# A change to a kernel

A Trainium2 kernel in raw Bass. Each change is traced through the code before it is run; then its result is given, and at the end why.

## The inputs

From the reference program:

~~~python
kernel_name = 'mk_xattn_ffn_d1_seqx_r2_9add9e'
~~~

The reference program's inputs, by name, type and shape:

~~~text
x: float32 [8, 512, 1024]
ctx_2048: float32 [8, 512, 1024]
L0_xattn_time_decay: float32 [1024]
L0_xattn_time_first: float32 [1024]
L0_ffn_Wg: float32 [1024, 4]
L0_ffn_bg: float32 [4]
L0_ffn_W1: float32 [4, 1024, 4096]
L0_ffn_W2: float32 [4, 4096, 1024]
~~~

## The kernel

This version passes the check below. Parts that the changes do not touch are left out, as marked.

~~~python
from contextlib import ExitStack
import concourse.bass as bass
from concourse import mybir
P = 128
F32 = mybir.dt.float32
F32R = mybir.dt.float32r
BF16 = mybir.dt.bfloat16
U32 = mybir.dt.uint32
ALU = mybir.AluOpType
ACT = mybir.ActivationFunctionType
AX_X = mybir.AxisListType.X
LN_EPS = 1e-5
EXP_LN_TABLE = 6
TOPK = 2
def at_least(engine, semaphore, value):
    if isinstance(value, int) and value <= 0:
        return
    engine.wait_ge(semaphore, value)
def token_mixing(nc, x, v, time_decay, time_first, w_gate, b_gate, out, z_dram, logits, ident):
    B, T, C = x.shape
    TT = T // P
    CC = C // P
    E = w_gate.shape[1]
    HALF = 512
    XB = 3
    NOW = 3
    RING = 4
# ... lines 28 to 31 left out
    with ExitStack() as ctx:
        def sb(name, shape, dt=F32):
            return ctx.enter_context(nc.sbuf_tensor(name, shape, dt))
        def ps(name, shape, dt=F32):
            return ctx.enter_context(nc.psum_tensor(name, shape, dt))
        def sem(name):
            return ctx.enter_context(nc.semaphore(name))
# ... lines 39 to 47 left out
        z_t = sb("z_t", [P, 2, CC, P])
        wg_sb = sb("wg_sb", [P, CC, E])
        bg_sb = sb("bg_sb", [P, E])
        td_sb = sb("td_sb", [P, CC])
        tf_sb = sb("tf_sb", [P, CC])
        decay = sb("decay", [P, CC])
        scale_a = sb("scale_a", [P, CC])
        scale_b = sb("scale_b", [P, CC])
        eps = sb("eps", [P, 1])
        two = sb("two", [P, 1])
        bn = sb("bn", [P, 2, TT, 2, 6])
        mv = sb("mv", [P, 2, TT, 2])
        ln_tmp = sb("ln_tmp", [P, 2, 4, TT])
        rstd = sb("rstd", [P, 2, TT])
        shift = sb("shift", [P, 2, TT])
        ps_dn = ps("ps_dn", [P, 2, 2, T])
        ps_y = ps("ps_y", [P, 2, HALF])
        ps_z = ps("ps_z", [P, HALF])
        ps_lg = ps("ps_lg", [P, HALF])
        x_in = [[sem(f"x_in{buf}_{t}") for t in range(TT)] for buf in range(XB)]
        v_in = [[sem(f"v_in{par}_{t}") for t in range(TT)] for par in range(2)]
        x1_out = sem("x1_out")
        z_out = sem("z_out")
        par_in = sem("par_in")
        eps_set = sem("eps_set")
        clipped = sem("clipped")
        dec_exp = sem("dec_exp")
        params_ready = sem("params_ready")
        ident_zero = sem("ident_zero")
        ident_ready = sem("ident_ready")
        bn_done = [sem("bn_in_done"), sem("bn_out_done")]
        mv_ready = [sem("mv_in_ready"), sem("mv_out_ready")]
        log_done = [sem("log_in_done"), sem("log_out_done")]
        seed_ready = [sem("seed_in_ready"), sem("seed_out_ready")]
        refine = sem("refine")
        ln_ready = [sem("ln_in_ready"), sem("ln_out_ready")]
        ek_ready = sem("ek_ready")
        ekv_ready = sem("ekv_ready")
        first_ekv = sem("first_ekv")
# ... lines 87 to 96 left out
        x1_ready = sem("x1_ready")
        z_ready = sem("z_ready")
        zt_ready = sem("zt_ready")
        zt_copied = sem("zt_copied")
        lg_done = sem("lg_done")
# ... lines 102 to 104 left out
        IN, OUT = 0, 1
        def z_buffer(b):
            return ek[:, (B - 1) % 2] if b == B - 1 else z_sb[:]
        def wide(k):
            return x_sb[0:E, B % XB, 0, k * T:(k + 1) * T]
        block = ctx.enter_context(nc.Block())
        @block.sync
        def _(sp):
            with nc.allow_non_contiguous_dma(reason="per-channel parameters, a few KB"):
                sp.dma_start(td_sb[:], time_decay.rearrange("(c p) -> p c", p=P)).then_inc(par_in, 16)
                sp.dma_start(tf_sb[:], time_first.rearrange("(c p) -> p c", p=P)).then_inc(par_in, 16)
            sp.dma_start(wg_sb[:], w_gate.rearrange("(c p) e -> p c e", p=P)).then_inc(par_in, 16)
            sp.dma_start(bg_sb[:], b_gate.unsqueeze(0).to_broadcast([P, E])).then_inc(par_in, 16)
            def load_x(b):
                for t in range(TT):
                    at_least(sp, x1_ready, 2 * TT * (b - XB) + TT + t + 1)
                    sp.dma_start(x_sb[:, b % XB, t], x_dram[b, :, t]).then_inc(x_in[b % XB][t], 16)
            def load_v(b):
                at_least(sp, dn_t_ready, CC * (b - 1))
                for t in range(TT):
                    sp.dma_start(v_sb[:, b % 2, t], v_dram[b, :, t]).then_inc(v_in[b % 2][t], 16)
            def store_x1(b):
                sp.wait_ge(x1_ready, 2 * TT * (b + 1))
                sp.dma_start(out_dram[b], x1_sb[:]).then_inc(x1_out, 16)
            def store_z(b):
                sp.wait_ge(z_ready, TT * (b + 1))
                sp.dma_start(z_out_dram[b], z_buffer(b)).then_inc(z_out, 16)
            load_x(0)
            load_v(0)
            load_x(1)
            for b in range(B):
                if b + 1 < B:
                    load_v(b + 1)
                if b + 2 < B:
                    load_x(b + 2)
                if b:
                    store_x1(b - 1)
                    store_z(b - 1)
            store_x1(B - 1)
            store_z(B - 1)
            sp.wait_ge(x1_out, 16 * B)
            sp.wait_ge(z_out, 16 * B)
        @block.gpsimd
        def _(pool):
            nc.gpsimd.memset(ident[:], 0.0).then_inc(ident_zero, 1)
            pool.wait_ge(ident_zero, 1)
            nc.gpsimd.affine_select(out=ident[:], in_=ident[:], compare_op=ALU.not_equal, fill=1.0, base=0,
                                    pattern=[[-1, P]], channel_multiplier=1).then_inc(ident_ready, 1)
            def weigh_values(b, t):
                pool.wait_ge(ek_ready, TT * b + t + 1)
                pool.wait_ge(v_in[b % 2][t], 16 * (b // 2 + 1))
                nc.gpsimd.tensor_tensor(v_sb[:, b % 2, t], ek[:, b % 2, t], v_sb[:, b % 2, t],
                                        ALU.mult).then_inc(ekv_ready, 1)
            def quotient(b, c):
                pool.wait_ge(recip_ready, CC * b + c + 1)
                nc.gpsimd.tensor_tensor(dn[:, c % RING], dn[:, c % RING],
                                        recip[:, c % 2].unsqueeze(1).to_broadcast([P, 2, T]),
                                        ALU.mult).then_inc(quot_ready, 1)
            def correct(b, c):
                at_least(pool, yt_ready, 2 * TT * (b - 1) + TT * (c // TT + 1))
                pool.wait_ge(factor_ready, CC * b + c + 1)
                nc.gpsimd.tensor_tensor(y_sb[:, c], dn[:, c % RING, 0], dn[:, c % RING, 1],
                                        ALU.mult).then_inc(y_ready, 1)
            for t in range(TT // 2):
                weigh_values(0, t)
            for b in range(B):
                weigh_after = {3: 0, 4: 1, 5: 2, 6: 3} if b == 0 else {0: 0, 2: 1, 4: 2, 6: 3}
                for c in range(CC):
                    quotient(b, c)
                    if b + 1 < B and c in weigh_after:
                        weigh_values(b + 1, weigh_after[c])
                    correct(b, c)
        @block.scalar
        def _(act):
            nc.scalar.add_instruction(mybir.InstLoadActFuncSet(
                act_func_set_id=EXP_LN_TABLE, name=nc.get_next_instruction_name(),
                engine=mybir.EngineType.Activation))
            act.wait_ge(par_in, 64)
            nc.scalar.activation(decay[:], td_sb[:], ACT.Exp).then_inc(dec_exp, 1)
            act.wait_ge(clipped, 2)
            nc.scalar.activation(scale_a[:], scale_a[:], ACT.Exp, scale=-1.0)
            nc.scalar.activation(scale_b[:], scale_b[:], ACT.Exp)
            act.wait_ge(dec_exp, 1)
            nc.scalar.activation(decay[:], decay[:], ACT.Exp, scale=-1.0).then_inc(params_ready, 1)
            act.wait_ge(eps_set, 2)
            def seed(side, b):
                act.wait_ge(mv_ready[side], b + 1)
                nc.scalar.activation(ln_tmp[:, side, 0], mv[:, side, :, 1], ACT.Ln,
                                     bias=eps[:, 0:1]).then_inc(log_done[side], 1)
                act.wait_ge(log_done[side], b + 1)
                nc.scalar.activation(ln_tmp[:, side, 1], ln_tmp[:, side, 0], ACT.Exp,
                                     scale=-0.5).then_inc(seed_ready[side], 1)
            def exp_k(b, t):
                if t == 0:
                    act.wait_ge(ln_ready[IN], b + 1)
                    at_least(act, dn_t_ready, CC * (b - 1))
                nc.scalar.activation(ek[:, b % 2, t], x_sb[:, b % XB, t], ACT.Exp, bias=shift[:, IN, t:t + 1],
                                     scale=rstd[:, IN, t:t + 1]).then_inc(ek_ready, 1)
            def reciprocal(b, c):
                n = CC * b + c
                act.wait_ge(dn_ready, n + 1)
                at_least(act, quot_ready, n - 1)
                nc.scalar.activation(recip[:, c % 2], dn[:, c % RING, 0], ACT.Ln).then_inc(ln_den, 1)
                act.wait_ge(ln_den, n + 1)
                nc.scalar.activation(recip[:, c % 2], recip[:, c % 2], ACT.Exp, scale=-1.0).then_inc(recip_ready, 1)
            def factor(b, c):
                n = CC * b + c
                act.wait_ge(quot_ready, n + 1)
                nc.scalar.activation(dn[:, c % RING, 0], dn[:, c % RING, 0], ACT.Identity, bias=two[:, 0:1],
                                     scale=-1.0).then_inc(factor_ready, 1)
            def copy_z_t(b, i):
                t, h = i // 2, i % 2
                act.wait_ge(zt_ready, CC * b + i + 1)
                at_least(act, lg_done, TT * b + t - 1)
                nc.scalar.copy(z_t[:, t % 2, 4 * h:4 * h + 4].rearrange("p c n -> p (c n)"),
                               ps_z[:]).then_inc(zt_copied, 1)
            def scaled_now(b, c):
                n = CC * b + c
                act.wait_ge(dn_t_ready, n + 1)
                at_least(act, dn_ready, n - NOW + 1)
                nc.scalar.activation(now[:, n % NOW], ps_dn[:, c % 2], ACT.Copy,
                                     scale=scale_b[:, c:c + 1]).then_inc(now_ready, 1)
            def normalise(b, t):
                if t == 0:
                    act.wait_ge(ln_ready[OUT], b + 1)
                    if b != B - 1:
                        at_least(act, z_out, 16 * b)
                        at_least(act, zt_ready, CC * b)
                nc.scalar.activation(z_buffer(b)[:, t], x1_sb[:, t], ACT.Identity, bias=shift[:, OUT, t:t + 1],
                                     scale=rstd[:, OUT, t:t + 1]).then_inc(z_ready, 1)
            def batch(b):
                for c in range(CC):
                    before = (b, c - 1) if c else (b - 1, CC - 1)
                    after = (b, c + 1) if c + 1 < CC else (b + 1, 0)
                    if before[0] >= 0:
                        reciprocal(*before)
                    if c == 4 and b:
                        seed(OUT, b - 1)
                    if c == 6 and b + 2 < B:
                        seed(IN, b + 2)
                    if b == 0 and c == 3:
                        seed(IN, 1)
                    if after[0] < B:
                        scaled_now(*after)
                    if b == 0:
                        if 3 <= c <= 6:
                            exp_k(1, c - 3)
                    elif c < TT and b + 1 < B:
                        exp_k(b + 1, c)
                    if c in (5, 6) and b:
                        normalise(b - 1, 2 * (c - 5))
                    if before[0] >= 0:
                        factor(*before)
                    if c in (5, 6) and b:
                        normalise(b - 1, 2 * (c - 5) + 1)
                    if c in (6, 7) and b and b != B - 1:
                        copy_z_t(b - 1, c - 6)
                    if c <= 5 and b >= 2:
                        copy_z_t(b - 2, c + 2)
            seed(IN, 0)
            for t in range(TT):
                exp_k(0, t)
            scaled_now(0, 0)
            for b in range(B):
                batch(b)
            reciprocal(B - 1, CC - 1)
            factor(B - 1, CC - 1)
            def copy_wide(k):
                act.wait_ge(lg_done, TT * (B - 1 + k))
                nc.scalar.copy(wide(k), ps_dn[0:E, 0, k]).then_inc(wide_copied, 1)
            for i in range(4):
                copy_z_t(B - 2, i)
            seed(OUT, B - 1)
            for t in range(TT):
                copy_z_t(B - 2, 4 + t)
                normalise(B - 1, t)
            for i in range(CC):
                copy_z_t(B - 1, i)
                if i == 1:
                    copy_wide(0)
            copy_wide(1)
        @block.vector
        def _(dve):
            nc.vector.memset(eps[:], LN_EPS).then_inc(eps_set, 1)
            nc.vector.memset(two[:], 2.0).then_inc(eps_set, 1)
            dve.wait_ge(par_in, 64)
            nc.vector.tensor_scalar(scale_a[:], tf_sb[:], 0.0, None, ALU.max).then_inc(clipped, 1)
            nc.vector.tensor_scalar(scale_b[:], tf_sb[:], 0.0, None, ALU.min).then_inc(clipped, 1)
            refined_so_far = [0]
            def stats_of(side, src, t, h):
                nc.vector.bn_stats(bn[:, side, t, h], src[:, t, h * HALF:(h + 1) * HALF]).then_inc(bn_done[side], 1)
            def input_stats(b, h):
                for t in range(TT):
                    if h == 0:
                        dve.wait_ge(x_in[b % XB][t], 16 * (b // XB + 1))
                    stats_of(IN, x_sb[:, b % XB], t, h)
            def aggregate(side, b):
                dve.wait_ge(bn_done[side], 2 * TT * (b + 1))
                for t in range(TT):
                    last = nc.vector.bn_aggr(mv[:, side, t], bn[:, side, t].rearrange("p h s -> p (h s)"))
                last.then_inc(mv_ready[side], 1)
            def refined(side, b):
                base = refined_so_far[0]
                refined_so_far[0] += 3
                s0, sq, fix = (ln_tmp[:, side, k] for k in (1, 2, 3))
                dve.wait_ge(seed_ready[side], b + 1)
                nc.vector.scalar_tensor_tensor(sq, s0, -0.5, s0, ALU.mult, ALU.mult).then_inc(refine, 1)
                dve.wait_ge(refine, base + 1)
                nc.vector.scalar_tensor_tensor(fix, mv[:, side, :, 1], LN_EPS, sq, ALU.add,
                                               ALU.mult).then_inc(refine, 1)
                dve.wait_ge(refine, base + 2)
                at_least(dve, (ek_ready, z_ready)[side], TT * b)
                nc.vector.scalar_tensor_tensor(rstd[:, side], fix, 1.5, s0, ALU.add, ALU.mult).then_inc(refine, 1)
                dve.wait_ge(refine, base + 3)
                nc.vector.scalar_tensor_tensor(shift[:, side], mv[:, side, :, 0], -1.0, rstd[:, side],
                                               ALU.mult, ALU.mult).then_inc(ln_ready[side], 1)
            def scan(b, c):
                n = CC * b + c
                dve.wait_ge(now_ready, n + 1)
                for k in range(2):
                    part = ps_dn[:, c % 2, k]
                    nc.vector.tensor_tensor_scan(part, decay[:, c:c + 1].to_broadcast([P, T]), part,
                                                 0.0, ALU.mult, ALU.add).then_inc(scan_done, 1)
            def combine(b, c):
                n = CC * b + c
                dve.wait_ge(scan_done, 2 * n + 2)
                at_least(dve, y_ready, n - RING + 1)
                nc.vector.tensor_copy(dn[:, c % RING, :, 0:1], ps_dn[:, c % 2, :, 0:1])
                nc.vector.scalar_tensor_tensor(dn[:, c % RING, :, 1:T], ps_dn[:, c % 2, :, 0:T - 1],
                                               scale_a[:, c:c + 1], now[:, n % NOW, :, 1:T], ALU.mult,
                                               ALU.add).then_inc(dn_ready, 1)
            def residual(b, h, t):
                i = TT * h + t
                cols = slice(h * HALF, (h + 1) * HALF)
                if i == 0:
                    at_least(dve, x1_out, 16 * b)
                if h == 0:
                    at_least(dve, z_ready, TT * (b - 1) + t + 1)
                dve.wait_ge(yt_ready, 2 * TT * b + i + 1)
                nc.vector.tensor_tensor(x1_sb[:, t, cols], x_sb[:, b % XB, t, cols], ps_y[:, i % 2],
                                        ALU.add).then_inc(x1_ready, 1)
            def output_stats(b, h):
                for t in range(TT):
                    dve.wait_ge(x1_ready, 2 * TT * b + TT * h + t + 1)
                    stats_of(OUT, x1_sb, t, h)
            def chunk(b, c):
                scan(b, c)
                combine(b, c)
            def batch(b):
                chunk(b, 0)
                if b:
                    output_stats(b - 1, 0)
                chunk(b, 1)
                if b:
                    residual(b - 1, 1, 0)
                    residual(b - 1, 1, 1)
                else:
                    input_stats(1, 0)
                chunk(b, 2)
                if b:
                    residual(b - 1, 1, 2)
                    residual(b - 1, 1, 3)
                else:
                    input_stats(1, 1)
                    aggregate(IN, 1)
                scan(b, 3)
                if b == 0:
                    refined(IN, 1)
                combine(b, 3)
                if b:
                    output_stats(b - 1, 1)
                    aggregate(OUT, b - 1)
                scan(b, 4)
                if b:
                    refined(OUT, b - 1)
                combine(b, 4)
                if b + 2 < B:
                    input_stats(b + 2, 0)
                chunk(b, 5)
                if b + 2 < B:
                    input_stats(b + 2, 1)
                    aggregate(IN, b + 2)
                scan(b, 6)
                if b + 2 < B:
                    refined(IN, b + 2)
                combine(b, 6)
                residual(b, 0, 0)
                residual(b, 0, 1)
                chunk(b, 7)
                residual(b, 0, 2)
                residual(b, 0, 3)
            input_stats(0, 0)
            input_stats(0, 1)
            aggregate(IN, 0)
            refined(IN, 0)
            for t in range(TT // 2, TT):
                dve.wait_ge(ek_ready, t + 1)
                dve.wait_ge(v_in[0][t], 16)
                nc.vector.tensor_tensor(v_sb[:, 0, t], ek[:, 0, t], v_sb[:, 0, t], ALU.mult).then_inc(first_ekv, 1)
            dve.wait_ge(params_ready, 1)
            for b in range(B):
                batch(b)
            output_stats(B - 1, 0)
            for t in range(TT):
                residual(B - 1, 1, t)
            output_stats(B - 1, 1)
            aggregate(OUT, B - 1)
            refined(OUT, B - 1)
            dve.wait_ge(router_done, 2)
            nc.vector.tensor_tensor(logits[:], ps_lg[:, 0:TT * B * E].rearrange("p (n e) -> p e n", e=E),
                                    bg_sb[:].unsqueeze(2).to_broadcast([P, E, TT * B]), ALU.add).then_inc(logits_out, 1)
            dve.wait_ge(logits_out, 1)
        @block.tensor
        def _(pe):
            pe.wait_ge(ident_ready, 1)
            pe.wait_ge(par_in, 64)
            def transpose_z(b, i):
                t, h = i // 2, i % 2
                pe.wait_ge(z_ready, TT * b + t + 1)
                at_least(pe, zt_copied, CC * b + i)
                for c in range(4):
                    last = nc.tensor.transpose(ps_z[:, c * P:(c + 1) * P],
                                               z_buffer(b)[:, t, (4 * h + c) * P:(4 * h + c + 1) * P], ident[:])
                last.then_inc(zt_ready, 1)
            def route(b, t):
                col = E * (TT * b + t)
                for h in range(2):
                    pe.wait_ge(zt_copied, CC * b + 2 * t + h + 1)
                    for c in range(4 * h, 4 * h + 4):
                        last = nc.tensor.matmul(ps_lg[:, col:col + E], z_t[:, t % 2, c], wg_sb[:, c],
                                                start=(c == 0), stop=(c == CC - 1))
                last.then_inc(lg_done, 1)
            def transpose_chunk(b, c):
                n = CC * b + c
                at_least(pe, dn_ready, n - 1)
                if c == 0:
                    pe.wait_ge(ek_ready, TT * (b + 1))
                for k, src in enumerate((ek, v_sb)):
                    if k == 1 and c == 0:
                        pe.wait_ge(ekv_ready, TT * b + TT // 2)
                        if b == 0:
                            pe.wait_ge(first_ekv, TT // 2)
                    for t in range(TT):
                        last = nc.tensor.transpose(ps_dn[:, c % 2, k, t * P:(t + 1) * P],
                                                   src[:, b % 2, t, c * P:(c + 1) * P], ident[:])
                last.then_inc(dn_t_ready, 1)
            def transpose_y(b, h, t):
                i = TT * h + t
                pe.wait_ge(y_ready, CC * b + CC // 2 * (h + 1))
                at_least(pe, x1_ready, 2 * TT * b + i - 1)
                for c in range(4):
                    last = nc.tensor.transpose(ps_y[:, i % 2, c * P:(c + 1) * P],
                                               y_sb[:, 4 * h + c, t * P:(t + 1) * P], ident[:])
                last.then_inc(yt_ready, 1)
            def batch(b):
                for c in range(CC):
                    if c + 1 < CC:
                        transpose_chunk(b, c + 1)
                    elif b + 1 < B:
                        transpose_chunk(b + 1, 0)
                    if b:
                        if c == 0:
                            transpose_y(b - 1, 1, 0)
                            transpose_y(b - 1, 1, 1)
                        if c == 1:
                            transpose_y(b - 1, 1, 2)
                            transpose_y(b - 1, 1, 3)
                    if c == 5:
                        transpose_y(b, 0, 0)
                        transpose_y(b, 0, 1)
                    if c == 6:
                        transpose_y(b, 0, 2)
                        transpose_y(b, 0, 3)
                    if c in (6, 7) and b and b != B - 1:
                        transpose_z(b - 1, c - 6)
                    if c <= 5 and b >= 2:
                        transpose_z(b - 2, c + 2)
                        if c % 2 == 0:
                            route(b - 2, c // 2)
                        if c == 5:
                            route(b - 2, TT - 1)
            transpose_chunk(0, 0)
            for b in range(B):
                batch(b)
            def route_wide(b, t):
                k = b - (B - 2)
                pe.wait_ge(zt_copied, CC * b + 2 * t + 2)
                for c in range(CC):
                    last = nc.tensor.matmul(ps_dn[0:E, 0, k, t * P:(t + 1) * P], wg_sb[:, c], z_t[:, t % 2, c],
                                            start=(c == 0), stop=(c == CC - 1))
                last.then_inc(lg_done, 1)
            def logits_back(k):
                pe.wait_ge(wide_copied, k + 1)
                for t in range(TT):
                    col = E * (TT * (B - 2 + k) + t)
                    last = nc.tensor.transpose(ps_lg[:, col:col + E], wide(k)[:, t * P:(t + 1) * P],
                                               ident[0:E, 0:E])
                last.then_inc(router_done, 1)
# ... lines 503 to 519 left out
def feed_forward(nc, w1, w2, z_dram, out_rows, logits, ident):
    E, D, H = w1.shape
    N = z_dram.shape[0]
    NT = N // P
    CAP = N // E
    ST = CAP // P
    KD = D // P
    HALF = 512
    DH = D // HALF
    BLOCKS = 2
    GROUPS = H // (P * BLOCKS)
    NB = GROUPS * BLOCKS
    TILES = ST * DH
    BITS = 3
    DIGIT = 1 << BITS
    ROUNDS = 30 // BITS
    LIMBS = 5
    w1_v = w1.rearrange("e (k p) (g n) -> e g p k n", p=P, n=P * BLOCKS)
    w2_v = w2.rearrange("e (g b p) n -> e g p b n", p=P, b=BLOCKS)
    with ExitStack() as ctx:
        def sb(name, shape, dt=F32, stack=ctx):
            return stack.enter_context(nc.sbuf_tensor(name, shape, dt))
        def ps(name, shape, dt=F32):
            return ctx.enter_context(nc.psum_tensor(name, shape, dt))
        def sem(name):
            return ctx.enter_context(nc.semaphore(name))
# ... lines 546 to 588 left out
        before = sb("before", [P, P], BF16, scratch)
# ... lines 590 to 594 left out
        ps_h = ps("ps_h", [P, 2, CAP])
        ps_y = ps("ps_y2", [P, 2, HALF])
        ps_x = ps("ps_x", [P, 2, HALF])
        w1_in, w2_in = sem("w1_in"), sem("w2_in")
        w1_hi_done, w1_lo_done = sem("w1_hi_done"), sem("w1_lo_done")
        w2_hi_done, w2_lo_done = sem("w2_hi_done"), sem("w2_lo_done")
        step = sem("step")
        const_done = sem("const_done")
        score_ready = sem("score_ready")
# ... lines 604 to 626 left out
        def over_groups(engine, body):
            body(0, 0)
            body(1, 1)
            with engine.Fori(2, GROUPS - 2, 2) as i:
                body(i, 0)
                body(i + 1, 1)
            body(GROUPS - 2, 0)
            body(GROUPS - 1, 1)
        def first_rows(s):
            assert CAP == D and ST == 4 * BLOCKS
            part = (h_hi, h_lo)[s // 4]
            return part[:, s // 2 % 2, s % 2].bitcast(F32)
        def x_bank(e, s, h):
            if isinstance(e, int) and e == 0 and s % 2:
                return ps_h[:, 0, h * HALF:(h + 1) * HALF]
            return ps_x[:, h]
        def hot_operands(e):
            return (iota_f[:].unsqueeze(1).to_broadcast([P, NT, P]),
                    slot_f[:, 0, e].unsqueeze(2).to_broadcast([P, NT, P]))
        block = ctx.enter_context(nc.Block())
        @block.sync
        def _(sp):
            def load(e, g):
                done = NB * e + BLOCKS * g
                at_least(sp, w1_hi_done, done)
                at_least(sp, w1_lo_done, done)
                sp.dma_start(w1_raw[:], w1_v[e, g]).then_inc(w1_in, 16)
                at_least(sp, w2_hi_done, done)
                at_least(sp, w2_lo_done, done)
                sp.dma_start(w2_raw[:], w2_v[e, g]).then_inc(w2_in, 16)
            load(0, 0)
            with sp.Fori(1, GROUPS) as g:
                load(0, g)
            with sp.Fori(1, E) as e:
                with sp.Fori(0, GROUPS) as g:
                    load(e, g)
        @block.gpsimd
        def _(pool):
            nc.gpsimd.iota(iota_u[:], [[1, P]], base=0, channel_multiplier=0).then_inc(const_done, 1)
            nc.gpsimd.iota(part_u[:], [[1, 1]], base=0, channel_multiplier=1).then_inc(const_done, 1)
            nc.gpsimd.iota(digits[:], [[1, DIGIT]], base=0, channel_multiplier=0).then_inc(const_done, 1)
            nc.gpsimd.memset(ones[:], 1.0).then_inc(const_done, 1)
            pool.wait_ge(const_done, 4)
            nc.gpsimd.affine_select(out=before[:], in_=ones[:], compare_op=ALU.is_gt, fill=0.0, base=0,
                                    pattern=[[1, P]], channel_multiplier=-1).then_inc(const_done, 1)
            pool.wait_ge(const_done, 5)
            nc.gpsimd.tensor_copy(iota_f[:], iota_u[:])
            pool.wait_ge(score_ready, 1)
            nc.gpsimd.tensor_copy(limbs[:, 0], score[:]).then_inc(limb_step, 1)
            pool.wait_ge(limb_step, 1)
            nc.gpsimd.tensor_tensor(rest[:, 0], score[:], limbs[:, 0], ALU.subtract).then_inc(limb_step, 1)
            pool.wait_ge(limb_step, 2)
            nc.gpsimd.tensor_copy(limbs[:, 1], rest[:, 0]).then_inc(limb_step, 1)
            pool.wait_ge(limb_step, 3)
            nc.gpsimd.tensor_tensor(rest[:, 1], rest[:, 0], limbs[:, 1], ALU.subtract).then_inc(limb_step, 1)
            pool.wait_ge(limb_step, 4)
            nc.gpsimd.tensor_copy(limbs[:, 2], rest[:, 1]).then_inc(limb_step, 1)
            def gather(e, s):
                n = ST * e + s
                at_least(pool, x_t_ready, 2 * (n - 1))
                nc.gpsimd.indirect_dma_start(
                    x_raw[:, s % 2], None, z_dram,
                    bass.IndirectOffsetOnAxis(ap=index[:, e, s:s + 1], axis=0)).then_inc(x_raw_in[s % 2], 16)
            def scatter(e, s):
                pool.wait_ge(y_added, 2 + TILES * (GROUPS * e + GROUPS - 1) + DH * (s + 1))
                nc.gpsimd.indirect_dma_start(
                    out_rows, bass.IndirectOffsetOnAxis(ap=index[:, e, s:s + 1], axis=0),
                    acc[:, s], None, compute_op=ALU.add).then_inc(scattered, 16)
            pool.wait_ge(index_ready, 1)
            for s in range(ST):
                nc.gpsimd.indirect_dma_start(
                    first_rows(s), None, z_dram,
                    bass.IndirectOffsetOnAxis(ap=index[:, 0, s:s + 1], axis=0)).then_inc(first_in[s], 16)
            pool.wait_ge(index_ready, E)
            for e in range(E):
                at_least(pool, scattered, 16 * ST * e)
                pool.sem_inc(acc_free, 1)
                if e + 1 < E:
                    gather(e + 1, 0)
                    gather(e + 1, 1)
                for s in range(ST):
                    if e + 1 < E and s + 2 < ST:
                        gather(e + 1, s + 2)
                    scatter(e, s)
            pool.wait_ge(scattered, 16 * ST * E)
        @block.scalar
        def _(act):
            def split_w1(n, b):
                act.wait_ge(w1_in, 8 * (n - b) + 16)
                at_least(act, h_mm_done, n)
                nc.scalar.copy(w1_hi[:, b], w1_raw[:, :, b * P:(b + 1) * P]).then_inc(w1_hi_done, 1)
            def split_w2(n, b, par):
                act.wait_ge(w2_in, 8 * (n - b) + 16)
                nc.scalar.copy(w2_hi[:, par, b], w2_raw[:, b]).then_inc(w2_hi_done, 1)
            def split_x(e, s):
                for h in range(2):
                    act.wait_ge(x_t_ready, 2 * ST * e + 2 * s + h + 1)
                    nc.scalar.copy(x_hi[:, 4 * h:4 * h + 4, s * P:(s + 1) * P],
                                   x_bank(e, s, h).rearrange("p (k n) -> p k n", n=P)).then_inc(x_hi_done, 1)
            def expert(e):
                last_expert = isinstance(e, int) and e == E - 1
                def group(g, par):
                    for b in range(BLOCKS):
                        n = NB * e + BLOCKS * g + b
                        if not (last_expert and isinstance(g, int) and g == GROUPS - 1 and b == BLOCKS - 1):
                            split_w1(n + 1, 1 - b)
                        act.wait_ge(h_mm_done, n + 2)
                        act.wait_ge(h_lo_done, n + 1)
                        nc.scalar.activation(h_sb[:], ps_h[:, b], ACT.Gelu).then_inc(gelu_done, 1)
                        split_w2(n, b, par)
                        act.wait_ge(gelu_done, n + 1)
                        nc.scalar.copy(h_hi[:, par, b], h_sb[:]).then_inc(h_hi_done, 1)
                over_groups(act, group)
            act.wait_ge(exp_in, 1)
            nc.scalar.activation(expd[:], t0[:], ACT.Exp).then_inc(expd_ready, 1)
            split_w1(0, 0)
            for s in range(ST):
                split_x(0, s)
            def expert_and_next(e):
                expert(e)
                for s in range(ST):
                    split_x(e + 1, s)
            expert_and_next(0)
            with act.Fori(1, E - 1) as e:
                expert_and_next(e)
            expert(E - 1)
        @block.vector
        def _(dve):
            made = [0]
            def then(instruction):
                made[0] += 1
                instruction.then_inc(step, 1)
                dve.wait_ge(step, made[0])
            def tt(o, a, b, op):
                return nc.vector.tensor_tensor(o, a, b, op)
# ... lines 762 to 791 left out
            SEARCH = 5
            base = made[0]
            cut_f, cand_f = cut[:].bitcast(F32), cand[:].bitcast(F32)
            with dve.Fori(0, ROUNDS) as i:
                done = base + SEARCH * i
                dve.wait_ge(step, done)
                tt(cand[:], cut[:].unsqueeze(2).to_broadcast([P, E, DIGIT]),
                   digits[:].unsqueeze(1).to_broadcast([P, E, DIGIT]), ALU.bitwise_or).then_inc(step, 1)
                dve.wait_ge(step, done + 1)
                tt(over[:], score[:].unsqueeze(2).to_broadcast([P, E, DIGIT - 1, NT]),
                   cand_f[:, :, 1:].unsqueeze(3).to_broadcast([P, E, DIGIT - 1, NT]), ALU.is_ge).then_inc(step, 1)
                dve.wait_ge(step, done + 2)
                with nc.allow_low_precision(reason="counts up to 32 are exact in bfloat16"):
                    nc.vector.tensor_reduce(counts[:], over[:], AX_X, ALU.add).then_inc(counts_ready, 1)
                nc.vector.tensor_scalar(digits[:], digits[:], BITS, None, ALU.logical_shift_right).then_inc(step, 1)
                dve.wait_ge(step, done + 3)
                dve.wait_ge(counted, i + 1)
                nc.vector.scalar_tensor_tensor(
                    cand_f[:, :, 1:], ps_x[:, 0, 0:E * (DIGIT - 1)].rearrange("p (e d) -> p e d", e=E),
                    float(CAP) - 0.5, cand_f[:, :, 1:], ALU.is_ge, ALU.mult).then_inc(step, 1)
                dve.wait_ge(step, done + 4)
                nc.vector.tensor_reduce(cut_f, cand_f, AX_X, ALU.max).then_inc(step, 1)
            made[0] = base + SEARCH * ROUNDS
            dve.wait_ge(step, made[0])
            cut_b = cut_f.unsqueeze(2).to_broadcast([P, E, NT])
            tt(masks[:, 0], score[:], cut_b, ALU.is_gt)
            then(tt(masks[:, 1], score[:], cut_b, ALU.is_equal))
            nc.vector.engine_nop().then_inc(masks_ready, 1)
            EN = E * NT
# ... lines 821 to 845 left out
            def one_hot(e):
                at_least(dve, slots_ready, e - 1)
                if e == 0:
                    dve.wait_ge(limb_step, 5)
                then(tt(token_hot[:, e % 2], *hot_operands(e), ALU.is_equal))
# ... lines 851 to 860 left out
            def read_lists(e):
                dve.wait_ge(slots_ready, e + 1)
                then(nc.vector.tensor_copy(picked[:].rearrange("p l s -> p (l s)"), ps_y[:, e % 2, 0:LIMBS * ST]))
                nc.vector.tensor_scalar(tok_f[:, 0], picked[:, 0], float(P), None, ALU.mult)
                then(tt(tok_f[:, 1], picked[:, 2], picked[:, 3], ALU.add))
                then(tt(index[:, e], tok_f[:, 0], picked[:, 1], ALU.add))
                nc.vector.engine_nop().then_inc(index_ready, 1)
                then(tt(weight[:, e], tok_f[:, 1], picked[:, 4], ALU.add))
            def split_w1(n, b):
                dve.wait_ge(w1_hi_done, n + 1)
                tt(w1_lo[:, b], w1_raw[:, :, b * P:(b + 1) * P], w1_hi[:, b].bitcast(F32),
                   ALU.subtract).then_inc(w1_lo_done, 1)
            def split_w2(n, b, par, half):
                cols = slice(half * HALF, (half + 1) * HALF)
                if half == 0:
                    dve.wait_ge(w2_hi_done, n + 1)
                low = tt(w2_lo[:, par, b, cols], w2_raw[:, b, cols], w2_hi[:, par, b, cols].bitcast(F32), ALU.subtract)
                if half == 1:
                    low.then_inc(w2_lo_done, 1)
            def split_h(n, b, par, half):
                cols = slice(half * HALF, (half + 1) * HALF)
                if half == 0:
                    dve.wait_ge(h_hi_done, n + 1)
                low = tt(h_lo[:, par, b, cols], h_sb[:, cols], h_hi[:, par, b, cols].bitcast(F32), ALU.subtract)
                if half == 1:
                    low.then_inc(h_lo_done, 1)
            def split_x(e, s):
                for h in range(2):
                    dve.wait_ge(x_hi_done, 2 * ST * e + 2 * s + h + 1)
                    cols = slice(s * P, (s + 1) * P)
                    tt(x_lo[:, 4 * h:4 * h + 4, cols], x_bank(e, s, h).rearrange("p (k n) -> p k n", n=P),
                       x_hi[:, 4 * h:4 * h + 4, cols].bitcast(F32), ALU.subtract).then_inc(x_lo_done, 1)
            def add_y(e, g, tile):
                s, dh = tile // DH, tile % DH
                a = acc[:, s, dh * HALF:(dh + 1) * HALF]
                if isinstance(g, int) and g == 0:
# ... lines 897 to 899 left out
                    nc.vector.tensor_scalar(a, ps_y[:, tile % 2], weight_now[:, s:s + 1], None,
                                            ALU.mult).then_inc(y_added, 1)
                    return
                dve.wait_ge(y_mm_done, TILES * (GROUPS * e + g) + tile + 1)
                nc.vector.scalar_tensor_tensor(a, ps_y[:, tile % 2], weight_now[:, s:s + 1], a, ALU.mult,
                                               ALU.add).then_inc(y_added, 1)
            def expert(e):
                last_expert = isinstance(e, int) and e == E - 1
# ... lines 908 to 947 left out
            def take_weights(e):
                if not (isinstance(e, int) and e == 0):
                    dve.wait_ge(y_added, 2 + TILES * GROUPS * e)
                nc.vector.tensor_copy(weight_now[:], weight[:, e]).then_inc(weight_set, 1)
                dve.wait_ge(weight_set, e + 1)
            def expert_and_next(e):
                take_weights(e)
                expert(e)
                for s in range(ST):
                    split_x(e + 1, s)
                    for dh in range(DH):
                        add_y(e, GROUPS - 1, DH * s + dh)
# ... lines 960 to 977 left out
            def lists(e):
                pe.wait_ge(hot_ready, e + 1)
                at_least(pe, index_ready, e - 1)
                for j in range(NT):
                    last = nc.tensor.matmul(ps_y[:, e % 2, 0:LIMBS * ST], token_hot[:, e % 2, j],
                                            payload[:, j].rearrange("p l s -> p (l s)"),
                                            start=(j == 0), stop=(j == NT - 1))
                last.then_inc(slots_ready, 1)
# ... lines 986 to 999 left out
            def product(out, hi_lo_l, hi_lo_r, k, count, first, stop):
                (lh, ll), (rh, rl) = hi_lo_l, hi_lo_r
                nc.tensor.matmul(out, lh, rh, start=first, stop=False)
                nc.tensor.matmul(out, lh, rl, start=False, stop=False)
                return nc.tensor.matmul(out, ll, rh, start=False, stop=stop)
            def hidden(e, g, b):
                n = NB * e + BLOCKS * g + b
                pe.wait_ge(w1_hi_done, n + 1)
                pe.wait_ge(w1_lo_done, n + 1)
                for half in range(2):
                    cols = slice(half * HALF, (half + 1) * HALF)
                    for k in range(KD):
                        last = product(ps_h[:, b, cols], (w1_hi[:, b, k], w1_lo[:, b, k]),
                                       (x_hi[:, k, cols], x_lo[:, k, cols]), k, KD, k == 0, k == KD - 1)
                last.then_inc(h_mm_done, 1)
# ... lines 1015 to 1030 left out
                def group(g, par):
                    for b in range(BLOCKS):
                        hidden(e, g, b)
                        if isinstance(g, int) and g == 0 and isinstance(e, int) and e == 0:
                            lists(2 + b)
                        if not (isinstance(g, int) and g == 0):
                            for tile in range(b * TILES // 2, (b + 1) * TILES // 2):
                                outputs(e, g - 1, 1 - par, tile)
# ... lines 1039 to 1045 left out
            def expert_and_next(e):
                expert(e)
                for s in range(ST):
                    transpose_x(e + 1, s)
                    for dh in range(DH):
                        outputs(e, GROUPS - 1, (GROUPS - 1) % 2, DH * s + dh)
# ... lines 1052 to 1057 left out
def build(nc, x, ctx_2048, L0_xattn_time_decay, L0_xattn_time_first, L0_ffn_Wg, L0_ffn_bg, L0_ffn_W1, L0_ffn_W2, out):
    B, T, C = x.shape
    E = L0_ffn_Wg.shape[1]
    z_dram = nc.dram_tensor("z_rows", (B * T, C), F32, kind="Internal").ap()
    with nc.sbuf_tensor("logits", [P, E, B * T // P], F32) as logits, nc.sbuf_tensor("ident", [P, P], F32) as ident:
        token_mixing(nc, x, ctx_2048, L0_xattn_time_decay, L0_xattn_time_first, L0_ffn_Wg, L0_ffn_bg, out, z_dram,
                     logits, ident)
        feed_forward(nc, L0_ffn_W1, L0_ffn_W2, z_dram, out.rearrange("b t c -> (b t) c"), logits, ident)
_INS = ['x', 'ctx_2048', 'L0_xattn_time_decay', 'L0_xattn_time_first', 'L0_ffn_Wg', 'L0_ffn_bg', 'L0_ffn_W1',
        'L0_ffn_W2']
def kernel(**inputs):
# ... lines 1069 to 1074 left out
    for name in _INS:
        a = _np.ascontiguousarray(inputs[name])
        arrays[f"in_{name}_dram"] = a
        args.append(nc.dram_tensor(f"in_{name}_dram", a.shape, _mybir.dt.from_np(a.dtype), kind="ExternalInput").ap())
    out = nc.dram_tensor("out_0_dram", inputs["x"].shape, _mybir.dt.float32, kind="ExternalOutput").ap()
# ... lines 1080 to 1083 left out
~~~

## The check

Each version is built for the chip and then run in the instruction-level simulator with its race detector on. The run must end, and the outputs must be finite and agree with the reference within bounds. A version can fail by a data race, a semaphore race, a deadlock, NaN or inf, wrong values, a read of memory that it has not written, or a refusal by the build. The simulator fills memory that was never written with NaN and refuses most reads of bytes that still belong to an earlier tile.

## Change 1, to the kernel above

~~~diff
--- before.py
+++ after.py
@@ -57,7 +57,7 @@
         two = sb("two", [P, 1])
         bn = sb("bn", [P, 2, TT, 2, 6])
         mv = sb("mv", [P, 2, TT, 2])
-        ln_tmp = sb("ln_tmp", [P, 2, 4, TT])
+        ln_tmp = sb("ln_tmp", [P, 2, 7, TT])
         rstd = sb("rstd", [P, 2, TT])
         shift = sb("shift", [P, 2, TT])
         ps_dn = ps("ps_dn", [P, 2, 2, T])
@@ -165,15 +165,40 @@
                 pool.wait_ge(factor_ready, CC * b + c + 1)
                 nc.gpsimd.tensor_tensor(y_sb[:, c], dn[:, c % RING, 0], dn[:, c % RING, 1],
                                         ALU.mult).then_inc(y_ready, 1)
+            made = [0]
+            def refined(side, b):
+                def step(instruction):
+                    made[0] += 1
+                    instruction.then_inc(refine, 1)
+                    pool.wait_ge(refine, made[0])
+                seed, var_e, neg_mean, square, fix, half = (ln_tmp[:, side, k] for k in range(1, 7))
+                pool.wait_ge(mv_ready[side], b + 1)
+                nc.gpsimd.tensor_scalar(var_e, mv[:, side, :, 1], LN_EPS, None, ALU.add)
+                step(nc.gpsimd.tensor_scalar(neg_mean, mv[:, side, :, 0], -1.0, None, ALU.mult))
+                pool.wait_ge(seed_ready[side], b + 1)
+                step(nc.gpsimd.tensor_tensor(square, seed, seed, ALU.mult))
+                step(nc.gpsimd.tensor_tensor(fix, square, var_e, ALU.mult))
+                step(nc.gpsimd.tensor_scalar(half, fix, -0.5, 1.5, ALU.mult, ALU.add))
+                at_least(pool, (ek_ready, z_ready)[side], TT * b)
+                step(nc.gpsimd.tensor_tensor(rstd[:, side], half, seed, ALU.mult))
+                nc.gpsimd.tensor_tensor(shift[:, side], neg_mean, rstd[:, side], ALU.mult).then_inc(ln_ready[side], 1)
+            refined(IN, 0)
             for t in range(TT // 2):
                 weigh_values(0, t)
             for b in range(B):
-                weigh_after = {3: 0, 4: 1, 5: 2, 6: 3} if b == 0 else {0: 0, 2: 1, 4: 2, 6: 3}
+                weigh_after = {2: 0, 3: 1, 4: 2, 5: 3} if b == 0 else {0: 0, 2: 1, 3: 2, 5: 3}
                 for c in range(CC):
                     quotient(b, c)
+                    if b == 0 and c == 1:
+                        refined(IN, 1)
+                    if b and c == 4:
+                        refined(OUT, b - 1)
+                    if b + 2 < B and c == 6:
+                        refined(IN, b + 2)
                     if b + 1 < B and c in weigh_after:
                         weigh_values(b + 1, weigh_after[c])
                     correct(b, c)
+            refined(OUT, B - 1)
         @block.scalar
         def _(act):
             nc.scalar.add_instruction(mybir.InstLoadActFuncSet(
@@ -229,7 +254,8 @@
                     act.wait_ge(ln_ready[OUT], b + 1)
                     if b != B - 1:
                         at_least(act, z_out, 16 * b)
-                        at_least(act, zt_ready, CC * b)
+                if b != B - 1:
+                    at_least(act, zt_ready, CC * (b - 1) + 2 * t + 2)
                 nc.scalar.activation(z_buffer(b)[:, t], x1_sb[:, t], ACT.Identity, bias=shift[:, OUT, t:t + 1],
                                      scale=rstd[:, OUT, t:t + 1]).then_inc(z_ready, 1)
             def batch(b):
@@ -238,29 +264,29 @@
                     after = (b, c + 1) if c + 1 < CC else (b + 1, 0)
                     if before[0] >= 0:
                         reciprocal(*before)
-                    if c == 4 and b:
+                    if c == 5 and b:
                         seed(OUT, b - 1)
-                    if c == 6 and b + 2 < B:
+                    if c == 7 and b + 2 < B:
                         seed(IN, b + 2)
-                    if b == 0 and c == 3:
+                    if b == 0 and c == 2:
                         seed(IN, 1)
                     if after[0] < B:
                         scaled_now(*after)
                     if b == 0:
-                        if 3 <= c <= 6:
-                            exp_k(1, c - 3)
+                        if 2 <= c <= 5:
+                            exp_k(1, c - 2)
                     elif c < TT and b + 1 < B:
                         exp_k(b + 1, c)
-                    if c in (5, 6) and b:
-                        normalise(b - 1, 2 * (c - 5))
+                    if c in (6, 7) and b:
+                        normalise(b - 1, 2 * (c - 6))
                     if before[0] >= 0:
                         factor(*before)
-                    if c in (5, 6) and b:
-                        normalise(b - 1, 2 * (c - 5) + 1)
-                    if c in (6, 7) and b and b != B - 1:
-                        copy_z_t(b - 1, c - 6)
-                    if c <= 5 and b >= 2:
-                        copy_z_t(b - 2, c + 2)
+                    if c in (6, 7) and b:
+                        normalise(b - 1, 2 * (c - 6) + 1)
+                    if c == 7 and b and b != B - 1:
+                        copy_z_t(b - 1, 0)
+                    if c <= 6 and b >= 2:
+                        copy_z_t(b - 2, c + 1)
             seed(IN, 0)
             for t in range(TT):
                 exp_k(0, t)
@@ -290,7 +316,6 @@
             dve.wait_ge(par_in, 64)
             nc.vector.tensor_scalar(scale_a[:], tf_sb[:], 0.0, None, ALU.max).then_inc(clipped, 1)
             nc.vector.tensor_scalar(scale_b[:], tf_sb[:], 0.0, None, ALU.min).then_inc(clipped, 1)
-            refined_so_far = [0]
             def stats_of(side, src, t, h):
                 nc.vector.bn_stats(bn[:, side, t, h], src[:, t, h * HALF:(h + 1) * HALF]).then_inc(bn_done[side], 1)
             def input_stats(b, h):
@@ -303,21 +328,6 @@
                 for t in range(TT):
                     last = nc.vector.bn_aggr(mv[:, side, t], bn[:, side, t].rearrange("p h s -> p (h s)"))
                 last.then_inc(mv_ready[side], 1)
-            def refined(side, b):
-                base = refined_so_far[0]
-                refined_so_far[0] += 3
-                s0, sq, fix = (ln_tmp[:, side, k] for k in (1, 2, 3))
-                dve.wait_ge(seed_ready[side], b + 1)
-                nc.vector.scalar_tensor_tensor(sq, s0, -0.5, s0, ALU.mult, ALU.mult).then_inc(refine, 1)
-                dve.wait_ge(refine, base + 1)
-                nc.vector.scalar_tensor_tensor(fix, mv[:, side, :, 1], LN_EPS, sq, ALU.add,
-                                               ALU.mult).then_inc(refine, 1)
-                dve.wait_ge(refine, base + 2)
-                at_least(dve, (ek_ready, z_ready)[side], TT * b)
-                nc.vector.scalar_tensor_tensor(rstd[:, side], fix, 1.5, s0, ALU.add, ALU.mult).then_inc(refine, 1)
-                dve.wait_ge(refine, base + 3)
-                nc.vector.scalar_tensor_tensor(shift[:, side], mv[:, side, :, 0], -1.0, rstd[:, side],
-                                               ALU.mult, ALU.mult).then_inc(ln_ready[side], 1)
             def scan(b, c):
                 n = CC * b + c
                 dve.wait_ge(now_ready, n + 1)
@@ -353,50 +363,41 @@
             def batch(b):
                 chunk(b, 0)
                 if b:
+                    residual(b - 1, 0, 2)
+                    residual(b - 1, 0, 3)
+                else:
+                    input_stats(1, 0)
+                chunk(b, 1)
+                if b:
                     output_stats(b - 1, 0)
-                chunk(b, 1)
+                else:
+                    input_stats(1, 1)
+                    aggregate(IN, 1)
+                chunk(b, 2)
                 if b:
                     residual(b - 1, 1, 0)
                     residual(b - 1, 1, 1)
-                else:
-                    input_stats(1, 0)
-                chunk(b, 2)
+                chunk(b, 3)
                 if b:
                     residual(b - 1, 1, 2)
                     residual(b - 1, 1, 3)
-                else:
-                    input_stats(1, 1)
-                    aggregate(IN, 1)
-                scan(b, 3)
-                if b == 0:
-                    refined(IN, 1)
-                combine(b, 3)
+                chunk(b, 4)
                 if b:
                     output_stats(b - 1, 1)
                     aggregate(OUT, b - 1)
-                scan(b, 4)
-                if b:
-                    refined(OUT, b - 1)
-                combine(b, 4)
+                chunk(b, 5)
                 if b + 2 < B:
                     input_stats(b + 2, 0)
-                chunk(b, 5)
+                chunk(b, 6)
                 if b + 2 < B:
                     input_stats(b + 2, 1)
                     aggregate(IN, b + 2)
-                scan(b, 6)
-                if b + 2 < B:
-                    refined(IN, b + 2)
-                combine(b, 6)
+                chunk(b, 7)
                 residual(b, 0, 0)
                 residual(b, 0, 1)
-                chunk(b, 7)
-                residual(b, 0, 2)
-                residual(b, 0, 3)
             input_stats(0, 0)
             input_stats(0, 1)
             aggregate(IN, 0)
-            refined(IN, 0)
             for t in range(TT // 2, TT):
                 dve.wait_ge(ek_ready, t + 1)
                 dve.wait_ge(v_in[0][t], 16)
@@ -404,12 +405,13 @@
             dve.wait_ge(params_ready, 1)
             for b in range(B):
                 batch(b)
+            residual(B - 1, 0, 2)
+            residual(B - 1, 0, 3)
             output_stats(B - 1, 0)
             for t in range(TT):
                 residual(B - 1, 1, t)
             output_stats(B - 1, 1)
             aggregate(OUT, B - 1)
-            refined(OUT, B - 1)
             dve.wait_ge(router_done, 2)
             nc.vector.tensor_tensor(logits[:], ps_lg[:, 0:TT * B * E].rearrange("p (n e) -> p e n", e=E),
                                     bg_sb[:].unsqueeze(2).to_broadcast([P, E, TT * B]), ALU.add).then_inc(logits_out, 1)
@@ -462,27 +464,18 @@
                         transpose_chunk(b, c + 1)
                     elif b + 1 < B:
                         transpose_chunk(b + 1, 0)
-                    if b:
-                        if c == 0:
-                            transpose_y(b - 1, 1, 0)
-                            transpose_y(b - 1, 1, 1)
-                        if c == 1:
-                            transpose_y(b - 1, 1, 2)
-                            transpose_y(b - 1, 1, 3)
-                    if c == 5:
-                        transpose_y(b, 0, 0)
-                        transpose_y(b, 0, 1)
-                    if c == 6:
-                        transpose_y(b, 0, 2)
-                        transpose_y(b, 0, 3)
-                    if c in (6, 7) and b and b != B - 1:
-                        transpose_z(b - 1, c - 6)
-                    if c <= 5 and b >= 2:
-                        transpose_z(b - 2, c + 2)
+                    if c == 7 and b and b != B - 1:
+                        transpose_z(b - 1, 0)
+                    if c <= 6 and b >= 2:
+                        transpose_z(b - 2, c + 1)
                         if c % 2 == 0:
                             route(b - 2, c // 2)
-                        if c == 5:
-                            route(b - 2, TT - 1)
+                    if c in (1, 2) and b:
+                        transpose_y(b - 1, 1, 2 * (c - 1))
+                        transpose_y(b - 1, 1, 2 * (c - 1) + 1)
+                    if c in (6, 7):
+                        transpose_y(b, 0, 2 * (c - 6))
+                        transpose_y(b, 0, 2 * (c - 6) + 1)
             transpose_chunk(0, 0)
             for b in range(B):
                 batch(b)
~~~

### Trace

1. The diff in order.
 - `ln_tmp` grows from 4 to 7 slots of TT floats per side.
 - Pool gains `refined`: semaphore `refine`, slots 1 to 6, `mv`, `rstd`, `shift`. The `weigh_after` positions change.
 - Scalar: `normalise` waits per tile on `zt_ready`. `seed`, `exp_k`, `normalise` and `copy_z_t` move to other c.
 - Vector loses `refined`. `residual`, `output_stats`, `input_stats` and `aggregate` move, and `residual(b, 0, 2..3)` goes into batch b+1 or the tail.
 - Tensor: `transpose_y` and `transpose_z`/`route` move.

2. Shapes. `4 * h + 4` gives CC=8 and `h * HALF` gives C=1024. `T` fills one ps_dn bank, so T=512 and TT=4. Counts up to 32 give B=8. `ln_tmp` grows by 2·3·4·4 = 96 bytes per partition. `range(1, 7)` yields six names, with top slot 6 inside 7.

3. Pool operands. All are SBUF fp32 [P,4], so the ban on PSUM for Pool is not touched. `half = -0.5*fix + 1.5`, `rstd = half*seed` and `shift = -mean*rstd` match the old formula. Slot 1 is written by Scalar before `seed_ready`. `var_e` has no increment of its own; does `fix` read it early? The neg_mean `step` comes behind it and its completion is awaited. The Trainium skill's GPSIMD page warns only about partitions written by a different core; here each core reads its own partitions. `shift` reads `rstd` after its `step` wait. This closes.

4. `refine` counting. Every call adds 5 and waits on each, with Pool as sole incrementer: 5, 10, ... 80 over 16 calls. `shift` increments `ln_ready` instead. No two engines feed one wait.

5. With DVE's `refined` gone, can `aggregate` overwrite `mv` while Pool reads it?
 - `aggregate(IN, 1)` follows chunk(0,1) and the `ek_ready` waits. `exp_k(0)` needs `ln_ready[IN]` 1, so refined(IN,0) has ended.
 - `aggregate(IN, 2)` follows combine(0,6), which needs y_ready 3, past Pool's c=1 refined(IN,1).
 - For a middle b=3, `aggregate(IN, 5)` follows y_ready 27, past batch 2.
 - `aggregate(OUT, b-1)` follows combine(b,4), which needs y_ready 8b+1, past refined(OUT,b-2) at batch b-1, c=4. For OUT the last one is in the tail after batch 7's combines; combine(7,7) needs y_ready 60, while refined(OUT,6) sits before correct(7,4), which makes 61. Is that enough? The tail runs residual(7,1,·), which need yt_ready from transpose_y awaiting y_ready 64. The tail transposes are partly unprinted, but residual(7,0,0) also waits z_ready 25, hence normalise(6,0), hence `ln_ready[OUT]` 7. Ordered.

6. Slots 0 and 1 rewritten by Scalar `seed`. seed(IN,b+2) at c=7 comes after exp_k(b+1,0) waited `ln_ready[IN]` b+2. seed(OUT,b-1) comes after normalise(b-2,0) waited its `ln_ready`. In batch 0, seed(IN,1) at c=2 follows exp_k(0,0). `rstd` and `shift` are guarded by `(ek_ready, z_ready)[side], TT * b`, kept from the old code.

7. Cycle in batch 0 around refined(IN,1)? Pool at c=1 holds after quotient(0,1). It needs mv_ready 2 (DVE after chunk 1, whose `now` is made at Scalar c=0) and seed(IN,1) at Scalar c=2, behind reciprocal(0,1). Scalar's scaled_now(0,3) then needs dn_t_ready 4, PE at c=2, which needs dn_ready 2. exp_k(1,0) receives ln_ready 2. factor(0,1) comes later and Pool's correct(0,1) follows. No cycle.

8. Middle batch, refined(OUT,b-1) at Pool c=4. Scalar c=5 runs reciprocal(b,4), then seed(OUT). DVE needs output_stats(b-1,1) after residual(b-1,1,3). PE at c=2 makes yt for i=6,7, waiting x1_ready 8(b-1)+5 and +6, which are residual(b-1,1,0..1) after chunk(b,2). Chunk 2 was transposed at PE c=1. There, i=4,5 wait x1_ready +3 and +4, which are residual(b-1,0,2..3) after chunk(b,0), and y_ready 8b, whose factor(b-1,7) sits in Scalar c=0 and needs only chunk(b,1) transposed earlier. Clear.

9. refined(IN,b+2) at Pool c=6, with seed at Scalar c=7 behind reciprocal(b,6). DVE aggregates after chunk(b,6), needing y_ready 8b+3. PE's transpose_chunk(b+1,0) needs ekv_ready 4(b+1)+2; the final weigh is now at Pool c=5, before the hold, and its exp_k was at Scalar c≤3 (c=5 for b=0). Does load_x(b+2) arrive? It needs x1_ready of residual(b-1,1,·), done after chunk 3. Yes.

10. End of batch: PE c=7 transpose_y(b,0,2) needs x1_ready 8b+1. residual(b,0,0) needs normalise(b-1,0) at Scalar c=6 and store_x1(b-1), issued in SP iteration b. Residual order is still h=0 t0..3, then h=1 t0..3, so x1_ready numbers keep their meaning. ps_y parity is guarded by `2 * TT * b + i - 1`. Pool's correct(b+1,0) needs yt_ready 8b+4 from this same place, free of its own result.

11. The z_sb relaxation: normalise(b',t) waits zt_ready 8(b'-1)+2t+2. With b'=3, t=0 it waits 18, which is both halves of tile 0 of batch 2; t=3 waits 24, all of it. Batch 0 gives values ≤0 and skips. `z_out` at t=0 still guards the store. Liveness: in batch b, z(b-2) index c+1 is transposed at PE c; indices 1 and 3 come at c=0 and 2, before Scalar c=6; 5 and 7 come at c=4 and 6, before Scalar c=7. Index 7 needs copy 6 at Scalar c=5.

12. Copies and routes. copy index c+1 at c; route(t) at c=2t needs copy 2t+1, made at c=2t. PE c=6 route 3 needs copy 7 at the end of Scalar c=6. Ahead of it are scaled_now(b,7), transposed first on PE, and normalise(b-1,0..1), neither dependent on PE's later transpose_y. Index 0 comes at c=7 and needs copy 7 of the previous batch and z_ready from c=6. z_t parity: index 6 needs lg 4b'+2, route 1 at c=2. Batch B-1 skips index 0, leaving B-2 whole for the tail, as `copy_z_t(B - 2, i)` from 0 expects.

13. Tail. residual(7,0,2..3) precede output_stats(7,0); yt 59 and 60 come from PE c=7. Pool's last refined(OUT,7) follows all corrects, needs seed(OUT,7) and z_ready 28. PE's tail lines are unprinted, but the counts they find are unchanged.

14. Forecast: no fault found. The riskiest access is Pool's unsynchronised-looking read of `mv` against the next `aggregate`, closed by `at_least(dve, y_ready, n - RING + 1)` and the `ln_ready` chain. The next is the z_sb reuse, closed by `CC * (b - 1) + 2 * t + 2`. A residual risk lies in a cycle through the omitted tail.

Verdict before the run: it passes the check (chance of passing: 86 in 100).

### Result

The version passed the check. It also gave the right result on a Trainium2 chip.

## Why change 1 passed

A near version failed with a data race:

~~~text
PsumBankConflict: PSUM bank conflict (core 0): Activation WRITE(ps_lg) and the earlier PE WRITE(ps_lg) both use PSUM bank 7, partitions 0-31, and nothing orders them: the earlier instruction is PE instruction #288 and engine Activation is only synchronized with PE instructions through #280.
Prior Instruction I-3074 :  PE Matmult out=[dt.float32@ps_lg_set+8:[[512, 128], [1, 4]]] in=[dt.float32@wg_sb_set+28:[[32, 128], [1, 4]], dt.float32@z_t_set+896:[[2048, 128], [1, 128]]] start_tensor_calc=False stop_tensor_calc=True tile_size=(128, 128) tile_position=(0, 0)  update:S[lg_done]++1
[cut]
~~~

From that version to this one (the hunks that bear on the fault; 7 others are left out):

~~~diff
--- before.py
+++ after.py
@@ -58,7 +58,5 @@
         bn = sb("bn", [P, 2, TT, 2, 6])
         mv = sb("mv", [P, 2, TT, 2])
-        ln_log = sb("ln_log", [P, 2, TT])
-        ln_seed = sb("ln_seed", [P, 2, TT])
-        ln_fix = sb("ln_fix", [P, 2, TT])
+        ln_tmp = sb("ln_tmp", [P, 2, 7, TT])
         rstd = sb("rstd", [P, 2, TT])
         shift = sb("shift", [P, 2, TT])
@@ -67,5 +65,4 @@
         ps_z = ps("ps_z", [P, HALF])
         ps_lg = ps("ps_lg", [P, HALF])
-        ps_ln = ps_lg[:, HALF // 2:HALF // 2 + 6 * TT].rearrange("p (s k t) -> p s k t", s=2, k=3)
         x_in = [[sem(f"x_in{buf}_{t}") for t in range(TT)] for buf in range(XB)]
         v_in = [[sem(f"v_in{par}_{t}") for t in range(TT)] for par in range(2)]
@@ -169,4 +166,22 @@
                 nc.gpsimd.tensor_tensor(y_sb[:, c], dn[:, c % RING, 0], dn[:, c % RING, 1],
                                         ALU.mult).then_inc(y_ready, 1)
+            made = [0]
+            def refined(side, b):
+                def step(instruction):
+                    made[0] += 1
+                    instruction.then_inc(refine, 1)
+                    pool.wait_ge(refine, made[0])
+                seed, var_e, neg_mean, square, fix, half = (ln_tmp[:, side, k] for k in range(1, 7))
+                pool.wait_ge(mv_ready[side], b + 1)
+                nc.gpsimd.tensor_scalar(var_e, mv[:, side, :, 1], LN_EPS, None, ALU.add)
+                step(nc.gpsimd.tensor_scalar(neg_mean, mv[:, side, :, 0], -1.0, None, ALU.mult))
+                pool.wait_ge(seed_ready[side], b + 1)
+                step(nc.gpsimd.tensor_tensor(square, seed, seed, ALU.mult))
+                step(nc.gpsimd.tensor_tensor(fix, square, var_e, ALU.mult))
+                step(nc.gpsimd.tensor_scalar(half, fix, -0.5, 1.5, ALU.mult, ALU.add))
+                at_least(pool, (ek_ready, z_ready)[side], TT * b)
+                step(nc.gpsimd.tensor_tensor(rstd[:, side], half, seed, ALU.mult))
+                nc.gpsimd.tensor_tensor(shift[:, side], neg_mean, rstd[:, side], ALU.mult).then_inc(ln_ready[side], 1)
+            refined(IN, 0)
             for t in range(TT // 2):
                 weigh_values(0, t)
@@ -193,10 +215,8 @@
             def seed(side, b):
                 act.wait_ge(mv_ready[side], b + 1)
-                nc.scalar.activation(ln_log[:, side], mv[:, side, :, 1], ACT.Ln,
+                nc.scalar.activation(ln_tmp[:, side, 0], mv[:, side, :, 1], ACT.Ln,
                                      bias=eps[:, 0:1]).then_inc(log_done[side], 1)
                 act.wait_ge(log_done[side], b + 1)
-                nc.scalar.activation(ps_ln[:, side, 0], ln_log[:, side], ACT.Exp,
-                                     scale=-0.5).then_inc(seed_ready[side], 1)
-                nc.scalar.activation(ln_seed[:, side], ln_log[:, side], ACT.Exp,
+                nc.scalar.activation(ln_tmp[:, side, 1], ln_tmp[:, side, 0], ACT.Exp,
                                      scale=-0.5).then_inc(seed_ready[side], 1)
             def exp_k(b, t):
@@ -310,21 +329,4 @@
                     last = nc.vector.bn_aggr(mv[:, side, t], bn[:, side, t].rearrange("p h s -> p (h s)"))
                 last.then_inc(mv_ready[side], 1)
-            def refined(side, b):
-                base = refined_so_far[0]
-                refined_so_far[0] += 3
-                seed, square, again = (ps_ln[:, side, k] for k in range(3))
-                mean, var = mv[:, side, :, 0], mv[:, side, :, 1]
-                dve.wait_ge(seed_ready[side], 2 * (b + 1))
-                nc.vector.scalar_tensor_tensor(square, seed, -0.5, ln_seed[:, side], ALU.mult, ALU.mult).then_inc(refine, 1)
-                dve.wait_ge(refine, base + 1)
-                nc.vector.scalar_tensor_tensor(ln_fix[:, side], var, LN_EPS, square, ALU.add,
-                                               ALU.mult).then_inc(refine, 1)
-                dve.wait_ge(refine, base + 2)
-                at_least(dve, (ek_ready, z_ready)[side], TT * b)
-                nc.vector.scalar_tensor_tensor(again, ln_fix[:, side], 1.5, seed, ALU.add, ALU.mult).then_inc(refine, 1)
-                nc.vector.scalar_tensor_tensor(rstd[:, side], ln_fix[:, side], 1.5, seed, ALU.add, ALU.mult)
-                dve.wait_ge(refine, base + 3)
-                nc.vector.scalar_tensor_tensor(shift[:, side], mean, -1.0, again,
-                                               ALU.mult, ALU.mult).then_inc(ln_ready[side], 1)
             def scan(b, c):
                 n = CC * b + c
~~~

The place most easily broken is where the LayerNorm scratch lives. Here `seed` writes `ln_tmp[:, side, 0]` and `ln_tmp[:, side, 1]`, and Pool's `refined` works in slots 1 to 6, all SBUF. `ps_lg` is therefore never written by Scalar.

The near version had `ps_ln = ps_lg[:, HALF // 2:HALF // 2 + 6 * TT]`, columns 256 to 279, and `seed` wrote `ps_ln[:, side, 0]`. The router fills columns 0 to 127 of the same bank. The message names an Activation write to `ps_lg` against a PE matmul at `ps_lg_set+8`. With E=4 and `z_t_set+896` that is `route(0, 2)` at c=7, the matmul that raises `lg_done`. The Activation instruction is not printed, but in the printed lines `seed`'s Exp into `ps_ln[:, side, 0]` is Scalar's only write to `ps_lg`. Nothing makes `seed` wait for that `route`. The rule is on the PSUM skill page: two engines collide per bank × 32-partition quadrant, even on disjoint columns. The message applies it to bank 7, partitions 0-31.

Moving `refined` off Vector also needs order on `mv` and the seed slot. Pool's `mv_ready` and `seed_ready` waits order the reads. The `y_ready` wait in `combine`, with Vector's `ek_ready` waits for `aggregate(IN, 1)` and `z_ready` and `ln_ready[OUT]` at the end, orders the next `aggregate`. The exact wait sites before each new `seed` order slot 1.

The trace in hindsight. Step 3 decided the point the near run exposes: "All are SBUF fp32 [P,4]". Step 5 closed the `mv` overwrite, including the tail, where y_ready 60 falls one short of 61 and z_ready 25 supplies the order. Recounted: 16 calls × 5 steps = 80 on `refine`; `zt_ready` 18 and 24 for b'=3; x1_ready 8(b-1)+5 and +6 for i=6, 7; yt 59 and 60 in the tail. Steps 5 and 13 rest partly on the left-out PE tail. The pass settles step 14's doubt about a cycle there for the simulator, and the chip run gave the right result too.

To carry over. When small-vector work and its scratch move between engines, list the PSUM bank of each operand and every other engine using that bank, whatever the columns. Then find the wait that orders each reused statistics slot, at the last iteration too.
